# A change to a kernel

A Trainium2 kernel in raw Bass. Each change is traced through the code before it is run; then its result is given, and at the end why.

## The inputs

From the reference program:

~~~python
kernel_name = 'mk_macaron_d4_jaxref_r8_7e680e'
~~~

The reference program's inputs, by name, type and shape:

~~~text
L0_attn_x: float32 [4, 1024, 128]
L0_attn_Wq: float32 [128, 128]
L0_attn_Wk: float32 [128, 128]
L0_attn_Wv: float32 [128, 128]
L0_attn_Wfc: float32 [128, 128]
L0_ffn_router_w: float32 [8, 128]
L0_ffn_w1: float32 [8, 512, 128]
L0_ffn_b1: float32 [8, 512]
L0_ffn_w2: float32 [8, 128, 512]
L0_ffn_b2: float32 [8, 128]
L1_attn_w_qkv: float32 [128, 384]
L1_attn_w_out: float32 [128, 128]
L1_attn_b_out: float32 [128]
L1_ffn_w_gate: int32 [384, 128]
L1_ffn_w_up: int32 [384, 128]
L1_ffn_w_down: int32 [128, 384]
L2_attn_Wq: float32 [128, 128]
L2_attn_bq: float32 [128]
L2_attn_Wk: float32 [128, 128]
L2_attn_bk: float32 [128]
L2_attn_Wv: float32 [128, 128]
L2_attn_bv: float32 [128]
L2_attn_gamma: float32 []
L2_ffn_router_w: float32 [128, 8]
L2_ffn_router_b: float32 [8]
L2_ffn_w1: float32 [8, 128, 512]
L2_ffn_b1: float32 [8, 512]
L2_ffn_w2: float32 [8, 512, 128]
L2_ffn_b2: float32 [8, 128]
L3_attn_time_maa_x: float32 [128]
L3_attn_time_maa_w: float32 [128]
L3_attn_time_maa_k: float32 [128]
L3_attn_time_maa_v: float32 [128]
L3_attn_time_maa_r: float32 [128]
L3_attn_time_maa_g: float32 [128]
L3_attn_time_maa_w1: float32 [128, 160]
L3_attn_time_maa_w2: float32 [5, 32, 128]
L3_attn_time_decay: float32 [128]
L3_attn_time_decay_w1: float32 [128, 64]
L3_attn_time_decay_w2: float32 [64, 128]
L3_attn_time_faaaa: float32 [16, 8]
L3_attn_W_r: float32 [128, 128]
L3_attn_W_k: float32 [128, 128]
L3_attn_W_v: float32 [128, 128]
L3_attn_W_g: float32 [128, 128]
L3_attn_W_o: float32 [128, 128]
L3_attn_ln_gamma: float32 [128]
L3_attn_ln_beta: float32 [128]
L3_ffn_W_r: float32 [128, 128]
L3_ffn_W_k: float32 [128, 128]
L3_ffn_W_v: float32 [128, 128]
L3_ffn_mu_r: float32 [128]
L3_ffn_mu_k: float32 [128]
~~~

## The kernel

This version passes the check below. Parts that the changes do not touch are left out, as marked.

~~~python
from contextlib import ExitStack
import numpy as np
import concourse.bass as bass
import concourse.mybir as mybir
F32 = mybir.dt.float32
BF16 = mybir.dt.bfloat16
I32 = mybir.dt.int32
U32 = mybir.dt.uint32
ALU = mybir.AluOpType
ACT = mybir.ActivationFunctionType
AX = mybir.AxisListType
P = 128
B, S, D = 4, 1024, 128
T = B * S
CH = 512
TPC = CH // P
NCH = T // CH
E = 8
FF = 512
# ... lines 20 to 27 left out
ROWS = E * REGION
# ... lines 29 to 32 left out
def need(eng, sem, count):
    if isinstance(count, int) and count <= 0:
        return
    eng.wait_ge(sem, count)
def bcast(ap, shape):
    return ap.broadcast_to(shape)
def per_token(ap, n):
    return bcast(ap[:].rearrange("p (t a) -> p t a", a=1), [P, TPC, n])
class Chain:
    def __init__(self, eng, sem, start):
        self.eng, self.sem, self.count = eng, sem, start
    def then(self, ins):
        ins.then_inc(self.sem, 1)
        self.count = self.count + 1
    def wait(self):
        need(self.eng, self.sem, self.count)
# ... lines 49 to 56 left out
    def sem(self, name):
        self.sems.append(self.nc.alloc_semaphore(name))
        return self.sems[-1]
# ... lines 60 to 66 left out
def open_net(nc, st, ins):
    n = Net()
    n.ins = ins
    def sb(name, shape, dt=F32):
        return st.enter_context(nc.sbuf_tensor(name, shape, dt))
# ... lines 72 to 92 left out
    n.bank = [st.enter_context(nc.psum_tensor(f"bank{i}", [P, 512], F32)) for i in range(8)]
# ... lines 94 to 97 left out
    n.L1_wv, n.L1_wout, n.L1_bout = sb("L1_wv", [P, D]), sb("L1_wout", [P, D]), sb("L1_bout", [P, D])
# ... lines 99 to 108 left out
class Norm:
    def __init__(self, nc, st, net, tag, dest, route, across=False, settled=False, joint=False, deep=False):
        self.across, self.settled, self.joint = across, settled, joint
        def sb(name, shape, dt=F32):
            return st.enter_context(nc.sbuf_tensor(f"{tag}_norm_{name}", shape, dt))
        def sem(name):
            return st.sem(f"{tag}_norm_{name}")
        self.nc, self.net, self.dest, self.route = nc, net, dest, route
# ... lines 117 to 135 left out
        self.turned, self.kept, self.x_whole = sem("turned"), sem("kept"), sem("x_whole")
# ... lines 137 to 146 left out
            self.over = sb("over", [P, E, NTT])
# ... lines 148 to 224 left out
    def pick(self, dve, c, bias):
# ... lines 226 to 228 left out
        def first_of(logits, top, found, one):
# ... lines 230 to 292 left out
        nc, net = self.nc, self.net
# ... lines 294 to 393 left out
        nc, net = self.nc, self.net
# ... lines 395 to 413 left out
    def keep(self, act, c, spread=True):
# ... lines 415 to 417 left out
        if self.route:
# ... lines 419 to 422 left out
            self.nc.scalar.activation(rows[:, :, :, D], self.view(self.net.back_row, c, TOPK).rearrange("p t k -> p k t"),
                                      ACT.Copy).then_inc(self.doubled, 1)
        else:
            self.nc.scalar.activation(self.view(self.dest, c), self.tbank[:].rearrange("p (t d) -> p t d", d=D),
                                      ACT.Copy).then_inc(self.kept, 1)
# ... lines 428 to 460 left out
def is_first(c):
    return isinstance(c, int) and c == 0
# ... lines 463 to 468 left out
def load_stage(nc, net, router):
    ins = net.ins
    with Scope(nc) as st:
        norm = Norm(nc, st, net, "ln0", net.xnT[0], True, joint=True)
# ... lines 473 to 477 left out
        first = [(net.ident, ins["ident"]), (net.rconst, ins["rconst"]), (net.L0_rw, ins["L0_rw"]), (net.tri, ins["tri"]),
# ... lines 479 to 513 left out
        def _(act):
            act.wait_ge(first_loaded, 16 * len(first))
# ... lines 516 to 542 left out
        def _(pe):
            pe.wait_ge(first_loaded, 16 * len(first))
# ... lines 545 to 557 left out
        def _(dve):
            dve.wait_ge(first_loaded, 16 * len(first))
# ... lines 560 to 579 left out
def moe_stage(nc, net, tag, layer, func, dest):
    with Scope(nc) as st:
        norm = Norm(nc, st, net, tag, dest, False) if dest is not None else None
        part = Part(nc, st, tag)
# ... lines 584 to 593 left out
        fetched = [part.sem(f"y_fetched{n}") for n in range(2)]
# ... lines 595 to 607 left out
        def _(sp):
            for i in range(SLOTS):
                if i % GROUP == 0:
                    first = slot_values(sp, net.slot_row, i, ROWS - P)
                need(sp, y_kept, i - RING + 1)
                sp.dma_start(xr[:, i % RING, :], net.xs_rows[bass.ds(first[i % GROUP], P), :]).then_inc(loaded[i % RING], 16)
# ... lines 614 to 618 left out
            for c in range(NCH if norm else 0):
                need(sp, combined, c - 1)
                sp.dma_start(yg[:, c % 2, :].rearrange("p (t r) -> p t r", t=TPC),
                             back[:, c * TPC:(c + 1) * TPC, :]).then_inc(fetched[c % 2], 16)
        @block.tensor
        def _(pe):
            def turn(i):
                pe.wait_ge(loaded[i % RING], 16 * (i // RING + 1))
                need(pe, xT_kept, i - 1)
                nc.tensor.transpose(tbank[i % 2][:, 0:P], xr[:, i % RING, 0:D], net.ident[:]).then_inc(turned, 1)
# ... lines 629 to 636 left out
            def down(i, first):
# ... lines 638 to 642 left out
                ins.then_inc(y_ready, 1)
            turn(0)
            turn(1)
            for s in range(SLOTS + 2):
# ... lines 647 to 651 left out
                if i >= 0:
                    if i % GROUP == 0:
                        first = slot_values(pe, net.slot_w, i, (E - 1) * FF)
# ... lines 655 to 658 left out
        def _(act):
            def prepare(i):
                need(act, hid_ready, i - WRING + 1)
                nc.scalar.activation(wr[:, i % WRING, :], w1[:, bass.ds(first[i % GROUP], FF)], ACT.Copy).then_inc(w_kept, 1)
                act.wait_ge(turned, i + 1)
                nc.scalar.activation(xT[:, i % 3, :], tbank[i % 2][:, 0:P], ACT.Copy).then_inc(xT_kept, 1)
            first = slot_values(act, net.slot_w, 0, (E - 1) * FF)
            prepare(0)
            prepare(1)
            for i in range(SLOTS):
                if i + 2 < SLOTS:
                    if (i + 2) % GROUP == 0:
                        first = slot_values(act, net.slot_w, i + 2, (E - 1) * FF)
# ... lines 672 to 687 left out
        def _(dve):
# ... lines 689 to 705 left out
            def keep_y(i):
                dve.wait_ge(bias_gated, i + 1)
                dve.wait_ge(y_ready, i + 1)
# ... lines 709 to 717 left out
            at = {}
# ... lines 719 to 727 left out
            def combine(c):
                x = norm.view(net.x, c)
                y = yg[:, c % 2, :].rearrange("p (t k d) -> p k t d", t=TPC, k=TOPK)
                dve.wait_ge(fetched[c % 2], 16 * (c // 2 + 1))
# ... lines 732 to 745 left out
H = 16
HD = D // H
class Part:
    def __init__(self, nc, st, tag):
        self.nc, self.st, self.tag = nc, st, tag
    def sb(self, name, shape, dt=F32):
        return self.st.enter_context(self.nc.sbuf_tensor(f"{self.tag}_{name}", shape, dt))
    def sem(self, name):
        return self.st.sem(f"{self.tag}_{name}")
class Returned:
    BUFS = 3
    def __init__(self, nc, st, net, tag, dest, bank, across=False):
        self.nc, self.net = nc, net
        part = Part(nc, st, tag + "_in")
        self.norm = Norm(nc, st, net, tag + "_in", dest, False, across=across, deep=True)
        self.norm.tbank = bank
        self.kept = self.norm.kept
        self.y = part.sb("y_back", [P, self.BUFS, TPC * TOPK * D])
        self.fetched = [part.sem(f"y_fetched{n}") for n in range(self.BUFS)]
# ... lines 765 to 767 left out
    def fetch(self, sp, c):
        rows = self.net.y_rows[0:Y_SPARE, :].rearrange("(t p k) d -> p t (k d)", p=P, k=TOPK)
        need(sp, self.combined, c - self.BUFS + 1)
        sp.dma_start(self.y[:, c % self.BUFS, :].rearrange("p (t r) -> p t r", t=TPC),
                     self.norm.view3(rows, c)).then_inc(self.fetched[c % self.BUFS], 16)
    def pair_sum(self, pool, c):
        y = self.pairs(c)
        pool.wait_ge(self.fetched[c % self.BUFS], 16 * (c // self.BUFS + 1))
# ... lines 776 to 783 left out
def head_mix_stage(nc, net, tag, src, dest, router):
    with Scope(nc) as st:
        norm = Norm(nc, st, net, tag, dest, True)
        part = Part(nc, st, tag)
# ... lines 788 to 792 left out
        top, den, rden = part.sb("top", [P, 2, H]), part.sb("den", [P, 2, H]), part.sb("rden", [P, 2, H])
        mixed_tiles, mixT = part.sb("mixed", [P, 2, CH]), part.sb("mixT", [P, CH])
        (qkv_ready, kv_kept, qk_done, s_ready, logit_ready, exp_ready, pv_done, sum_ready, mixed, own, mix_turned,
         mixT_kept, y_ready, y_added) = (part.sem(k) for k in (
             "qkv_ready", "kv_kept", "qk_product_done", "score_ready", "logit_ready", "exp_ready", "pv_product_done",
             "sum_ready", "tile_mixed", "dve_step", "mix_turned", "mixT_kept", "y_ready", "y_added"))
        qkv_bank, s_bank, m_bank, y_bank = net.bank[0:2], net.bank[2:4], net.bank[4:6], net.bank[6]
# ... lines 800 to 809 left out
        def _(pe):
# ... lines 811 to 837 left out
            def project(c):
# ... lines 839 to 842 left out
                ins.then_inc(y_ready, 1)
            qkv(0)
            for n in range(-3, NTT):
# ... lines 846 to 855 left out
                if after == 2:
                    pe.wait_ge(y_added, c)
# ... lines 858 to 866 left out
            pe.wait_ge(y_added, c + 1)
# ... lines 868 to 870 left out
        def _(act):
            def keep(n):
                at = D if is_summed(n) else 2 * D
                act.wait_ge(qkv_ready, n + 1)
                need(act, mixed, n - KV + 1)
                nc.scalar.activation(kv[:, n % KV, :], qkv_bank[n % 2][:, at:at + 2 * D], ACT.Copy).then_inc(kv_kept, 1)
            def exp(n):
# ... lines 878 to 883 left out
                nc.scalar.activation(prob_of(n), logit[:, n % 2, :], ACT.Exp, scale=HD ** -0.5).then_inc(exp_ready, 1)
            def keep_mix(c):
                need(act, y_ready, c)
                act.wait_ge(mix_turned, c + 1)
                nc.scalar.activation(mixT[:], y_bank[:], ACT.Copy).then_inc(mixT_kept, 1)
# ... lines 889 to 911 left out
        def _(pool):
            def times_values(n):
                a = summed_before(n)
                pool.wait_ge(exp_ready, n + 1)
# ... lines 916 to 919 left out
                nc.gpsimd.tensor_tensor(prod_pv[:, a % 2, :].rearrange("p (t h d) -> p t h d", h=H, d=HD),
                                        bcast(p.rearrange("p t (h z) -> p t h z", z=1), shape),
                                        bcast(v.rearrange("p (t z) d -> p t z d", z=1), shape), ALU.mult).then_inc(pv_done, 1)
# ... lines 923 to 936 left out
        def _(dve):
            STEPS = 3
            chain = Chain(dve, own, 0)
            def times_keys(n):
                dve.wait_ge(kv_kept, n + 1)
                need(dve, s_ready, n - QK + 1)
                at = D if is_summed(n) else 0
                shape = [P, HD, H, H]
                q, k = grid(qkv_bank[n % 2][:, 0:D], H), grid(kv[:, n % KV, at:at + D], H)
                nc.vector.tensor_tensor(prod_qk[:, n % QK, :].rearrange("p (d h t) -> p d h t", h=H, t=H),
                                        bcast(q.rearrange("p d (h z) -> p d h z", z=1), shape),
                                        bcast(k.rearrange("p (d z) t -> p d z t", z=1), shape), ALU.mult).then_inc(qk_done, 1)
            def below_top(n):
# ... lines 950 to 953 left out
                chain.wait()
# ... lines 955 to 957 left out
            def share(n):
                dve.wait_ge(exp_ready, n + 1)
                chain.then(nc.vector.tensor_reduce(den[:, n % 2, :], grid(prob_of(n), H), AX.X, ALU.add))
                chain.wait()
                chain.then(nc.vector.reciprocal(rden[:, n % 2, :], den[:, n % 2, :]))
            def scale(n):
                c, i = divmod(n, TPC)
                need(dve, mix_turned, c - 1)
                chain.wait()
                nc.vector.tensor_tensor(grid(mixed_tiles[:, c % 2, i * P:(i + 1) * P], HD), grid(m_bank[n % 2][:, 0:D], HD),
                                        bcast(grid(rden[:, n % 2, :], 1), [P, H, HD]), ALU.mult).then_inc(mixed, 1)
# ... lines 969 to 974 left out
            def sum_values(n):
                chain.wait()
                chain.then(nc.vector.tensor_reduce(m_bank[n % 2][:, 0:D], own_pv[:].rearrange("p (m t) -> p m t", t=H),
                                                   AX.X, ALU.add))
            def add(c):
                x = net.x[:, c * CH:(c + 1) * CH]
                dve.wait_ge(y_ready, c + 1)
                nc.vector.tensor_tensor(x, x, y_bank[:], ALU.add).then_inc(y_added, 1)
                dve.wait_ge(y_added, c + 1)
# ... lines 984 to 1017 left out
def swiglu_stage(nc, net, tag, src, dest, router, preload=(), after_experts=False):
    with Scope(nc) as st:
        norm = Norm(nc, st, net, tag, dest, router is not None, joint=router is not None)
        router = router or Router()
        part = Part(nc, st, tag)
# ... lines 1023 to 1027 left out
        gu_ready, silu_ready, h_ready, y_ready, y_added = (
            part.sem(k) for k in ("gate_up_ready", "silu_ready", "h_ready", "y_ready", "y_added"))
# ... lines 1030 to 1041 left out
        def _(pe):
# ... lines 1043 to 1050 left out
            def down(c):
# ... lines 1052 to 1057 left out
                ins.then_inc(y_ready, 1)
# ... lines 1059 to 1136 left out
        def _(dve):
# ... lines 1138 to 1142 left out
            def add(c):
                x = net.x[:, bass.ds(c * CH, CH)]
                dve.wait_ge(y_ready, c + 1)
                nc.vector.scalar_tensor_tensor(x, net.bank[4][:], 0.5, x, ALU.mult, ALU.add).then_inc(y_added, 1)
                dve.wait_ge(y_added, c + 1)
            def body(c, depth):
                before, gates = depth > 0, depth > 1 and norm.route
# ... lines 1150 to 1190 left out
HPB = S // CH
TPB = S // P
# ... lines 1193 to 1197 left out
GROUP_ROWS = P // 2
QRING = 4
HRING = 2 * QRING
LEAD = 3
MROWS = 3
VCOL = 32
HEADS_SUMMED = 3
SUM_COLS = HEADS_SUMMED * (HD + 1)
def slot(t, h, start, rows):
    at = (h % 2) * GROUP_ROWS + start
# ... lines 1208 to 1210 left out
    for parts, t, runs in ((q_parts, net.Q, Q_RUNS), (k_parts, net.K, K_RUNS)):
        for at, count, p, step in runs:
# ... lines 1213 to 1215 left out
def rope_stage(nc, net, tag, src, q_parts, k_parts):
    with Scope(nc) as st:
        part = Part(nc, st, tag)
# ... lines 1219 to 1223 left out
        set_up, heads_clear, qk_ready, v_ready, turned = (
            part.sem(k) for k in ("set_up", "heads_clear", "qk_ready", "v_ready", "turned"))
# ... lines 1226 to 1228 left out
        stored = [part.sem(f"parts_stored{hf}") for hf in range(HPB)]
# ... lines 1230 to 1234 left out
        def _(sp):
# ... lines 1236 to 1247 left out
            for hf in range(HPB):
                sp.wait_ge(stored[hf], 16 * 2 * NPART * B)
# ... lines 1250 to 1263 left out
        def _(act):
            def body(c, b, hf):
                need(act, stored[hf], 16 * 2 * NPART * b)
                for p in range(NPART):
                    for w in "qk":
                        act.wait_ge(part_in[w], c * NPART + p + 1)
                        nc.scalar.activation(split[w][:, hf, p, :], full[w][:, p, :], ACT.Copy).then_inc(part_out[w], 1)
                    if p == 0:
# ... lines 1272 to 1275 left out
                        nc.scalar.activation(v, net.bank[4][:].rearrange("p (t h d) -> p t h d", h=H, d=HD),
                                             ACT.Copy).then_inc(v_kept, 1)
# ... lines 1278 to 1293 left out
        def _(dve):
            def body(c, b, hf):
                pos = slice(hf * CH, (hf + 1) * CH)
                for n, w in enumerate("qk"):
                    dve.wait_ge(qk_ready, 4 * c + 2 * n + 2)
                    nc.vector.tensor_tensor(rot[w][:], net.bank[2 * n][:], cos[:, pos], ALU.mult)
                    nc.vector.tensor_tensor(rot2[w][:], net.bank[2 * n + 1][:], sin[:, pos], ALU.mult).then_inc(turned, 1)
                    need(dve, part_out[w], NPART * c)
                    dve.wait_ge(turned, 2 * c + n + 1)
# ... lines 1303 to 1306 left out
                                            ALU.subtract).then_inc(part_in["q"], 1)
            batches(dve, body)
def attention_stage(nc, net, tag, dest, q_parts, k_parts, router):
    with Scope(nc) as st:
        assert router is None
        norm = Norm(nc, st, net, tag, dest, False)
        part = Part(nc, st, tag)
        RING = 5
        PAIRS = TPB // 2
        AHEAD = H - 2
        NMRING = 2
        SPANS = (3, 3, 3, 3, 2, 2)
        V1 = HD + 1
        pT = part.sb("pT", [P, RING, S])
        mx = part.sb("mx", [P, 2, TPB, HPB])
# ... lines 1322 to 1328 stand in the diff
        o = part.sb("o", [P, 2, TPB, D])
        oT = part.sb("oT", [P, S])
        loaded = net.heads_loaded
# ... lines 1332 to 1341 stand in the diff
        nm_rows = small_bank[0:TPB, 0:P]
        gather_bank = small_bank[:, P:P + TPC * HPB * SUM_COLS]
        block = st.block()
        first_of = [sum(SPANS[:g]) for g in range(len(SPANS))]
        def span(h):
            g = max(g for g in range(len(SPANS)) if first_of[g] <= h)
            return g, h - first_of[g], SPANS[g]
        def opens(h):
            return span(h)[1] == 0
        def closes(h):
            g, at, size = span(h)
            return at == size - 1
        def closed(u):
            if u < 0:
                return 0
            b, h = divmod(u, H)
            return b * len(SPANS) + span(h)[0] + (1 if closes(h) else 0)
        def ahead(b, h):
            if h < H:
                return b, h
            return None if is_last(b, B) else (b + 1, h - H)
        def before(b, h):
            if h > 0:
                return b, h - 1
            return None if is_first(b) else (b - 1, H - 1)
        def chunk(b, hf):
            return b * HPB + hf
# ... lines 1369 to 1371 left out
        def _(sp):
# ... lines 1373 to 1377 left out
            def body(b):
                for h in range(H):
                    rows(b, h)
                    fetched = ahead(b, h + HRING - 1)
                    if fetched:
                        need(sp, s_ready, (b * H + h) * TPB * HPB)
                        load_head(net, sp, q_parts, k_parts, *fetched)
# ... lines 1385 to 1390 left out
            for n in range(HRING):
                sp.wait_ge(loaded[n], 16 * NLOADS * B * H // HRING)
            for n in range(2):
                sp.wait_ge(m_rows[n], 16 * MROWS * B * H // 2)
        @block.tensor
        def _(pe):
            def big(b, h, qt, hf):
                if qt == 0 and hf == 0:
                    pe.wait_ge(loaded[h % HRING], (b * (H // HRING) + h // HRING + 1) * 16 * NLOADS)
                n = ((b * H + h) * TPB + qt) * HPB + hf
                need(pe, a_used, n - 2)
                nc.tensor.matmul(a_bank[n % 3][:], slot(net.Q, h, 0, KROWS)[:, qt * P:(qt + 1) * P],
                                 slot(net.K, h, 0, KROWS)[:, hf * CH:(hf + 1) * CH], start=True, stop=True).then_inc(a_ready, 1)
            def turn(b, h):
# ... lines 1405 to 1411 stand in the diff
                    pe.wait_ge(m_rows[h % 2], (b * (H // 2) + h // 2 + 1) * 16 * MROWS)
                n = ((b * H + h) * TPB + kt) * HPB + hf
                need(pe, exp_ready, n - 3 + 1)
                nc.tensor.matmul(s_bank[n % 3][:], slot(net.K, h, 0, KROWS + MROWS)[:, kt * P:(kt + 1) * P],
                                 slot(net.Q, h, 0, KROWS + MROWS)[:, hf * CH:(hf + 1) * CH],
                                 start=True, stop=True).then_inc(s_ready, 1)
            def pv(b, h, pair):
                if pair == 0:
                    pe.wait_ge(v_ready, b * H + h + 1)
                    need(pe, sums_kept, closed(b * H + h - 1))
                pe.wait_ge(exp_ready, ((b * H + h) * TPB + 2 * pair + 2) * HPB)
                for odd in range(2):
                    kt = 2 * pair + odd
                    for hf in range(HPB):
                        at = (odd * HPB + hf) * VCOL
                        ins = nc.tensor.matmul(pv_bank[at:at + VCOL, :], vb[:, h, kt, :],
                                               pT[:, p_at(b, h, kt), hf * CH:(hf + 1) * CH],
                                               start=(opens(h) and pair == 0), stop=(closes(h) and pair == PAIRS - 1),
                                               skip_group_check=True)
                ins.then_inc(pv_step, 1)
            def gather(b, h):
                u = b * H + h
                done = closed(u)
# ... lines 1435 to 1441 stand in the diff
                for i in range(TPC):
                    ins = nc.tensor.matmul(gather_bank[:, i * W:(i + 1) * W], sums[:, i * P:(i + 1) * P],
                                           pv_sel[:], start=True, stop=True)
                ins.then_inc(gathered, 1)
            def turn_o(b, hf):
                for i in range(TPC):
                    ins = nc.tensor.transpose(y_bank[:, i * P:(i + 1) * P], o[:, b % 2, i * HPB + hf, :], net.ident[:])
                ins.then_inc(o_turned, 1)
            def project(b, hf):
                pe.wait_ge(oT_kept, chunk(b, hf) + 1)
                for i in range(TPC):
                    t = slice(hf * CH + i * P, hf * CH + (i + 1) * P)
                    ins = nc.tensor.matmul(y_bank[:, i * P:(i + 1) * P], oT[:, t], net.L1_wout[:], start=True, stop=True)
# ... lines 1455 to 1462 stand in the diff
                if h in (5, 7):
                    norm.turn(pe, chunk(b, h // 7))
            def end_taken(b, h):
# ... lines 1466 to 1472 stand in the diff
                if is_first(b):
                    for h in range(LEAD):
                        for qt in range(TPB):
                            for hf in range(HPB):
                                big(b, h, qt, hf)
                        if h == 0:
                            turn(b, h)
                for h in range(H):
                    fetched, last, turned = ahead(b, h + LEAD), before(b, h), ahead(b, h + 1)
                    for kt in range(TPB):
                        for hf in range(HPB):
                            if fetched:
                                big(*fetched, kt, hf)
                            small(b, h, kt, hf)
                        if kt == 1:
                            if last:
                                pv(*last, PAIRS - 1)
                            if not is_first(b) and h > 0:
                                end_taken(b - 1, h - 1)
                            if turned:
                                turn(*turned)
                        if kt >= 3 and kt % 2 == 1:
                            pv(b, h, (kt - 3) // 2)
                        if kt == 4 and last and closes(last[1]):
                            gather(*last)
# ... lines 1498 to 1502 left out
            for h in range(H):
                end_of_sequence(B - 1, h)
                end_taken(B - 1, h)
        @block.scalar
        def _(act):
            def exp(b, h, kt):
                n = (b * H + h) * TPB + kt
                need(act, pv_step, (n - RING) // 2 + 1)
                for hf in range(HPB):
                    act.wait_ge(s_ready, n * HPB + hf + 1)
                    nc.scalar.activation(pT[:, p_at(b, h, kt), hf * CH:(hf + 1) * CH], s_bank[(n * HPB + hf) % 3][:], ACT.Exp,
                                         scale=HD ** -0.5).then_inc(exp_ready, 1)
            def rounded(b, h, n):
                u = b * H + h
                if n == 0:
                    act.wait_ge(nm_turned, u + 1)
                    nc.scalar.activation(rem[:, 0, :], nm_rows, ACT.Copy).then_inc(round_step, 1)
                    need(act, m_rows[h % 2], (b * (H // 2) + h // 2) * 16 * MROWS)
                else:
                    act.wait_ge(rem_step, 2 * u + n)
                ins = nc.scalar.activation(mparts[:, h % 2, n, :], rem[:, n, :] if n else nm_rows, ACT.Copy)
                ins.then_inc(m_ready if n == 2 else round_step, 1)
            def evacuate(b, h):
                done = closed(b * H + h)
# ... lines 1527 to 1537 stand in the diff
                if kt == 0 and h in (6, 8):
                    norm.keep(act, chunk(b, h // 8), spread=False)
            def body(b):
                if is_first(b):
                    for n in range(3):
                        rounded(b, 0, n)
                for h in range(H):
                    last, turned = before(b, h), ahead(b, h + 1)
                    for kt in range(TPB):
                        exp(b, h, kt)
                        if kt == 1 and last and closes(last[1]):
# ... lines 1549 to 1558 stand in the diff
        @block.gpsimd
        def _(pool):
            def remainders(b, h):
                u = b * H + h
                for n in range(2):
                    pool.wait_ge(round_step, 3 * u + 2 + n)
                    nc.gpsimd.tensor_tensor(rem[:, n + 1, :], rem[:, n, :], mparts[:, h % 2, n, :],
                                            ALU.subtract).then_inc(rem_step, 1)
            def copy_v(b, h):
# ... lines 1568 to 1573 stand in the diff
            def body(b):
                if is_first(b):
                    nc.gpsimd.memset(vb[:], 0.0).then_inc(v_clear, 1)
                    pool.wait_ge(v_clear, 1)
                    for h in range(3):
                        copy_v(b, h)
                    remainders(b, 0)
# ... lines 1581 to 1595 stand in the diff
            def largest(b, h, qt):
                v = b * H + h
                for hf in range(HPB):
                    n = (v * TPB + qt) * HPB + hf
                    dve.wait_ge(a_ready, n + 1)
                    nc.vector.tensor_reduce(mx[:, h % 2, qt, hf:hf + 1], a_bank[n % 3][:], AX.X, ALU.max).then_inc(a_used, 1)
                if qt == TPB - 1:
# ... lines 1603 to 1637 stand in the diff
                if qt == 1 and h in (4, 6):
                    norm.apply(dve, chunk(b, h // 6))
            def body(b):
                if is_first(b):
                    for h in range(LEAD):
# ... lines 1643 to 1658 stand in the diff
NEXP = 8
PW = 2 * P + 2
DEN_EPS = 1e-6
class Powers:
    def __init__(self, nc, net, part):
        self.nc, self.net = nc, net
        self.gamma = part.sb("gamma", [P, NEXP])
        self.bits, self.nbits = part.sb("bits", [P, NEXP, PW]), part.sb("nbits", [P, NEXP, PW])
        self.causal, self.factor = part.sb("causal", [P, P]), part.sb("factor", [P, PW])
        self.loaded, self.step = part.sem("power_loads"), part.sem("power_step")
    def load(self, sp):
        ins = self.net.ins
        for t, src in ((self.bits[:], ins["bits"]), (self.nbits[:], ins["nbits"]), (self.causal[:], ins["causal"]),
                       (self.gamma[:, 0:1], ins["gamma"].partition_broadcast(P))):
            sp.dma_start(t, src).then_inc(self.loaded, 16)
        sp.wait_ge(self.loaded, 64)
    def squares(self, dve):
        step = Chain(dve, self.step, 0)
        dve.wait_ge(self.loaded, 64)
        step.then(self.nc.vector.memset(self.net.power[:], 1.0))
        for k in range(1, NEXP):
            before = self.gamma[:, k - 1:k]
            step.then(self.nc.vector.tensor_tensor(self.gamma[:, k:k + 1], before, before, ALU.mult))
# ... lines 1682 to 1695 left out
def decay_stage(nc, net, tag, src, dest, router):
    with Scope(nc) as st:
        norm = Norm(nc, st, net, tag, dest, True, across=True, joint=True)
        part = Part(nc, st, tag)
# ... lines 1700 to 1704 left out
        den, rden, y = part.sb("den", [P, B]), part.sb("rden", [P, B]), part.sb("y", [P, B, D])
# ... lines 1706 to 1812 left out
        def _(dve):
# ... lines 1814 to 1842 left out
            def divide(n):
# ... lines 1844 to 1888 left out
def rwkv_ffn_stage(nc, net, tag, src, dest, weights, out=None):
    with Scope(nc) as st:
        norm = Norm(nc, st, net, tag, dest, False) if dest is not None else None
        part = Part(nc, st, tag)
# ... lines 1893 to 1895 left out
        late_clear, late_kept, folded, k_ready, r_ready, acted, squared, y_ready, y_added, x_whole, stored = (
            part.sem(k) for k in ("late_clear", "late_kept", "folded", "k_ready", "r_ready", "acted", "squared", "y_ready",
                                  "y_added", "x_whole_here", "stored"))
        k_bank, r_bank, y_bank = (net.bank[0], net.bank[3]), (net.bank[1], net.bank[4]), (net.bank[2], net.bank[7])
# ... lines 1900 to 1902 left out
        def _(sp):
# ... lines 1904 to 1907 left out
            else:
                dst = out.rearrange("(t p) d -> p t d", p=P)
                x = net.x[:].rearrange("p (t d) -> p t d", d=D)
                for c in range(NCH):
                    sp.wait_ge(x_whole, c + 1)
# ... lines 1913 to 1915 left out
        def _(pe):
            def keys(c):
# ... lines 1918 to 1926 left out
                pe.wait_ge(late_kept, c // HPB + 1)
                for i in range(TPC):
                    at = c * CH + i * P
                    before = late[:, c // HPB % 2, :] if begins and i == 0 else src[:, at - 1:at + P - 1]
# ... lines 1931 to 1934 left out
            def values(c):
# ... lines 1936 to 1940 left out
                ins.then_inc(y_ready, 1)
# ... lines 1942 to 1952 left out
        def _(act):
            def first_tile_late(c):
# ... lines 1955 to 1958 left out
                nc.scalar.activation(late[:, c // HPB % 2, 1:P], src[:, c * CH:c * CH + P - 1], ACT.Copy).then_inc(late_kept, 1)
# ... lines 1960 to 1999 left out
        def _(dve):
# ... lines 2001 to 2011 left out
            def add(c):
                x = net.x[:, c * CH:(c + 1) * CH]
                dve.wait_ge(acted, 2 * c + 2)
                dve.wait_ge(y_ready, c + 1)
                nc.vector.tensor_tensor(gated[:, c % 2, :], y_bank[c % 2][:], sig[:, c % 2, :], ALU.mult).then_inc(y_added, 1)
                dve.wait_ge(y_added, c + 1)
                nc.vector.scalar_tensor_tensor(x, gated[:, c % 2, :], 0.5, x, ALU.mult, ALU.add).then_inc(x_whole, 1)
            fold()
            for c in range(-2, NCH + 2):
# ... lines 2021 to 2030 left out
                if 0 <= c - 1 < NCH:
                    add(c - 1)
                    if norm:
                        dve.wait_ge(x_whole, c)
# ... lines 2035 to 2041 left out
        self.net = net
# ... lines 2043 to 2057 left out
    def wait(self, eng):
        eng.wait_ge(self.loads, 16 * len(self.mats))
def time_mix_stage(nc, net, tag, src, dest, weights):
    with Scope(nc) as st:
        norm = Norm(nc, st, net, tag, dest, False)
        part = Part(nc, st, tag)
        W, K, V, R, G = range(NMIX)
        xx, x3 = part.sb("xx", [P, CH]), part.sb("x_first_mix", [P, CH])
# ... lines 2066 to 2091 left out
        w_bank, out_bank, y_bank = net.bank[1], net.bank[6], net.bank[7]
# ... lines 2093 to 2099 left out
        def _(pe):
            weights.wait(pe)
            def hidden(c):
                pe.wait_ge(x3_ready, c + 1)
                need(pe, k_kept, c)
                nc.tensor.matmul(k_bank[:], w1[:, 0:P], x3[:], start=True, stop=True).then_inc(m_ready, 1)
                need(pe, v_kept, c)
                nc.tensor.matmul(v_bank[0:TM, :], w1[:, P:P + TM], x3[:], start=True, stop=True).then_inc(m_ready, 1)
# ... lines 2108 to 2163 left out
            for c in range(NCH):
                last = c - 1
# ... lines 2166 to 2202 left out
        def _(act):
# ... lines 2204 to 2220 left out
            def keep(c, dst, bank, ready, kept):
                act.wait_ge(ready, c + 1)
                nc.scalar.activation(dst[:], bank[:], ACT.Copy).then_inc(kept, 1)
            def squares(c):
                act.wait_ge(yc_ready, c + 1)
                nc.scalar.activation(yc[:], y_bank[:], ACT.Copy).then_inc(yc_kept, 1)
                nc.scalar.activation(sq[:], y_bank[:], ACT.Square).then_inc(sq_ready, 1)
# ... lines 2228 to 2243 left out
            for c in range(NCH):
                last = c - 1
# ... lines 2246 to 2285 left out
        def _(dve):
            weights.wait(dve)
            chain = Chain(dve, own, 0)
            def tokens(c):
                return src[:, c * CH:(c + 1) * CH]
            def first_mix(c):
# ... lines 2292 to 2299 left out
                chain.wait()
                nc.vector.scalar_tensor_tensor(x3[:], xx[:], vec["maa_x"], cur, ALU.mult, ALU.add).then_inc(x3_ready, 1)
            def mix(c, f):
# ... lines 2303 to 2307 left out
                chain.wait()
# ... lines 2309 to 2320 left out
            def step(c, j):
# ... lines 2322 to 2325 left out
                if j == 0:
                    dve.wait_ge(wd_ready, c + 1)
                    chain.wait()
# ... lines 2329 to 2345 left out
            def add(c):
                x = net.x[:, c * CH:(c + 1) * CH]
                dve.wait_ge(out_ready, c + 1)
                nc.vector.tensor_tensor(x, x, out_bank[:], ALU.add).then_inc(out_added, 1)
# ... lines 2350 to 2353 left out
            for c in range(NCH):
                last = c - 1
# ... lines 2356 to 2387 left out
        part = Part(nc, st, tag)
        q_parts, k_parts = (nc.dram_tensor(f"{tag}_{w}_parts", [NPART, P, T], BF16, kind="Internal").ap() for w in "qk")
        net.heads_loaded = [part.sem(f"heads_loaded{n}") for n in range(HRING)]
        net.v1 = part.sb("v1", [P, T // P, H * (HD + 1)])
        net.Q, net.K = part.sb("Q", [P, QRING, S], BF16), part.sb("K", [P, QRING, S], BF16)
# ... lines 2393 to 2395 left out
    net.cos, net.sin = (st.enter_context(nc.sbuf_tensor(k, [P, S], F32)) for k in ("cos", "sin"))
    return (net.cos, net.ins["cos"]), (net.sin, net.ins["sin"])
def build(nc, ins, out):
    with Scope(nc) as st:
        net = open_net(nc, st, ins)
# ... lines 2401 to 2403 left out
        net.w1 = experts.enter_context(nc.sbuf_tensor("w1", [P, E, FF], F32))
        net.bs = experts.enter_context(nc.sbuf_tensor("bs", [P, E, BCOLS], F32))
        net.w2 = experts.enter_context(nc.sbuf_tensor("w2", [P, E, FC, D], F32))
# ... lines 2407 to 2421 left out
        for n, stage in enumerate(stages[:STAGES]):
            if n == 5:
                tables.close()
            if n == 9:
                experts.close()
                last = TimeMixWeights(nc, net, Part(nc, st.enter_context(Scope(nc)), "mix3"))
# ... lines 2428 to 2432 left out
def lay_out(inputs):
# ... lines 2434 to 2455 left out
    turned = (np.arange(H)[:, None] * HD + half[None, :]).reshape(-1)
# ... lines 2457 to 2518 left out
~~~

## The check

Each version is built for the chip and then run in the instruction-level simulator with its race detector on. The run must end, and the outputs must be finite and agree with the reference within bounds. A version can fail by a data race, a semaphore race, a deadlock, NaN or inf, wrong values, a read of memory that it has not written, or a refusal by the build. The simulator fills memory that was never written with NaN and refuses most reads of bytes that still belong to an earlier tile. The race detector takes semaphore waits and drains, with what follows from them, as order. Queue order serves between TensorE's matmuls and transposes, except in the row-tile case below; on another engine it does not order a compute instruction's write after an earlier compute instruction's read, whatever the distance. It also counts as data races, when nothing orders them, two engines on one PSUM bank and 32-partition quadrant, reads included; two matmuls from different row tiles of one tiling mode into one bank and quadrant; and two Pool instructions in which different Q7 cores both read or both write the same 16 partitions, the cores being counted from each operand's start partition. A wait on an engine's compute instruction covers its earlier compute instructions. Most reads of SBUF or PSUM bytes last written under another tensor's name are refused, padding included.

## Change 1, to the kernel above

~~~diff
--- before.py
+++ after.py
@@ -1322,7 +1322,7 @@
         nm = part.sb("nm", [P, NMRING, TPB])
         rem = part.sb("m_rem", [TPB, 3, P])
         mparts = part.sb("m_parts", [TPB, 2, 3, P], BF16)
-        rd = part.sb("rden", [P, 2, TPB, HEADS_SUMMED])
+        pvs = part.sb("pv_sums", [P, TPC * HPB * SUM_COLS])
         vb = part.sb("vb", [P, H, TPB, VCOL])
         sums = part.sb("sums", [P, CH])
         pv_sel = part.sb("pv_sel", [P, HPB * SUM_COLS])
@@ -1332,10 +1332,10 @@
         m_rows = [part.sem(f"m_rows{n}") for n in range(2)]
         experts = part.sem("experts_loaded")
         (sel_loaded, v_clear, v_ready, a_ready, a_used, nm_ready, nm_turned, m_ready, s_ready, exp_ready, pv_step, sums_kept,
-         gathered, o_ready, round_step, rem_step, over_step, o_turned, oT_kept, y_ready, y_added) = (part.sem(k) for k in (
+         gathered, pv_taken, o_ready, round_step, rem_step, o_turned, oT_kept, y_ready, y_taken, y_added) = (part.sem(k) for k in (
              "sel_loaded", "v_clear", "v_ready", "a_ready", "a_used", "nm_ready", "nm_turned", "m_ready", "s_ready",
-             "exp_ready", "pv_step", "sums_kept", "gathered", "o_ready", "round_step", "rem_step", "over_step", "o_turned",
-             "oT_kept", "y_ready", "y_added"))
+             "exp_ready", "pv_step", "sums_kept", "gathered", "pv_taken", "o_ready", "round_step", "rem_step", "o_turned",
+             "oT_kept", "y_ready", "y_taken", "y_added"))
         a_bank, s_bank = net.bank[0:3], net.bank[3:6]
         pv_bank, small_bank = net.bank[6], net.bank[7]
         norm.tbank = y_bank = small_bank
@@ -1405,7 +1405,7 @@
                 v = b * H + h
                 pe.wait_ge(nm_ready, v + 1)
                 need(pe, m_ready, v)
-                need(pe, o_ready, closed(v - 3))
+                need(pe, pv_taken, closed(v - 3))
                 nc.tensor.transpose(nm_rows, nm[:, v % NMRING, :], net.ident[:]).then_inc(nm_turned, 1)
             def small(b, h, kt, hf):
                 if kt == 0 and hf == 0:
@@ -1435,7 +1435,7 @@
                 if done == 1:
                     pe.wait_ge(sel_loaded, 16)
                 pe.wait_ge(sums_kept, done)
-                need(pe, o_ready, done - 1)
+                need(pe, pv_taken, done - 1)
                 if ahead(b, h + 2):
                     pe.wait_ge(round_step, (u + 2) * 3 + 2)
                 W = HPB * SUM_COLS
@@ -1455,8 +1455,9 @@
                 ins.then_inc(y_ready, 1)
             def end_of_sequence(b, h):
                 if h in (0, 1, 2, 3, 5, 7):
-                    pe.wait_ge(o_ready, closed(min((b + 1) * H + h, B * H) - 1))
+                    pe.wait_ge(pv_taken, closed(min((b + 1) * H + h, B * H) - 1))
                 if h in (0, 1):
+                    pe.wait_ge(o_ready, closed((b + 1) * H - 1))
                     turn_o(b, h)
                 if h in (2, 3):
                     project(b, h - 2)
@@ -1466,7 +1467,7 @@
                 if h in (0, 1):
                     pe.wait_ge(oT_kept, chunk(b, h) + 1)
                 if h in (2, 3):
-                    pe.wait_ge(y_added, chunk(b, h - 2) + 1)
+                    pe.wait_ge(y_taken, chunk(b, h - 2) + 1)
                 if h in (5, 7):
                     pe.wait_ge(norm.kept, chunk(b, h // 7) + 1)
             def body(b):
@@ -1527,11 +1528,20 @@
                 act.wait_ge(pv_step, (b * H + h + 1) * PAIRS)
                 need(act, gathered, done - 1)
                 nc.scalar.activation(sums[:], pv_bank[:], ACT.Copy).then_inc(sums_kept, 1)
+            def take_sums(b, h):
+                done = closed(b * H + h)
+                act.wait_ge(gathered, done)
+                need(act, o_ready, done - 1)
+                nc.scalar.activation(pvs[:], gather_bank, ACT.Copy).then_inc(pv_taken, 1)
             def end_of_sequence(b, h, kt):
+                if kt == 0 and h in (3, 4):
+                    c = chunk(b, h - 3)
+                    act.wait_ge(y_ready, c + 1)
+                    nc.scalar.activation(oT[:, (h - 3) * CH:(h - 2) * CH], y_bank[:], ACT.Copy).then_inc(y_taken, 1)
                 if kt == 0 and h in (1, 2):
                     c = chunk(b, h - 1)
                     act.wait_ge(o_turned, c + 1)
-                    need(act, y_ready, c - 1)
+                    need(act, y_added, c - 1)
                     nc.scalar.activation(oT[:, (h - 1) * CH:h * CH], y_bank[:], ACT.Copy).then_inc(oT_kept, 1)
                 if kt >= 4 and h in (4, 6):
                     norm.spread_tile(act, chunk(b, h // 6), kt - 4)
@@ -1549,10 +1559,13 @@
                             evacuate(*last)
                         if kt in (2, 3, 4) and turned:
                             rounded(*turned, kt - 2)
+                        if kt == 5 and last and closes(last[1]):
+                            take_sums(*last)
                         if not is_first(b):
                             end_of_sequence(b - 1, h, kt)
             every_sequence(body)
             evacuate(B - 1, H - 1)
+            take_sums(B - 1, H - 1)
             for h in range(H):
                 for kt in range(TPB):
                     end_of_sequence(B - 1, h, kt)
@@ -1568,6 +1581,25 @@
                 need(pool, pv_step, ((b - 1) * H + h + 1) * PAIRS)
                 nc.gpsimd.tensor_copy(vb[:, h, :, span(h)[1] * V1:(span(h)[1] + 1) * V1],
                                       net.v1[:, bass.ds(b * TPB, TPB), h * (HD + 1):(h + 1) * (HD + 1)]).then_inc(v_ready, 1)
+            def over(b, h):
+                g, at, size = span(h)
+                pool.wait_ge(pv_taken, closed(b * H + h))
+                if g == 0:
+                    need(pool, o_turned, (b - 1) * HPB)
+                pv = pvs[:].rearrange("p (t s e) -> p t s e", s=HEADS_SUMMED, e=V1)[:, :, 0:size]
+                first = first_of[g] * HD
+                nc.gpsimd.tensor_tensor(o[:, b % 2, :, first:first + size * HD].rearrange("p t (s d) -> p t s d", d=HD),
+                                        pv[:, :, :, 0:HD], bcast(pv[:, :, :, HD:HD + 1], [P, TPB, size, HD]),
+                                        ALU.divide).then_inc(o_ready, 1)
+            def add(b, h):
+                c = chunk(b, h - 3)
+                x = net.x[:, bass.ds(c * CH, CH)]
+                x3 = x.rearrange("p (t d) -> p t d", d=D)
+                b_out = bcast(net.L1_bout[:].rearrange("p (a d) -> p a d", a=1), [P, TPC, D])
+                pool.wait_ge(y_taken, c + 1)
+                nc.gpsimd.tensor_tensor(x, x, oT[:, (h - 3) * CH:(h - 2) * CH], ALU.add).then_inc(y_added, 1)
+                pool.wait_ge(y_added, c + 1)
+                nc.gpsimd.tensor_tensor(x3, x3, b_out, ALU.add).then_inc(norm.x_whole, 1)
             def end_of_sequence(b, h):
                 if h in (3, 5):
                     norm.rstd_pow(pool, chunk(b, h // 5))
@@ -1581,15 +1613,22 @@
                     for h in range(3, AHEAD):
                         copy_v(b, h)
                 for h in range(H):
-                    turned, copied = ahead(b, h + 1), ahead(b, h + AHEAD)
+                    turned, copied, last = ahead(b, h + 1), ahead(b, h + AHEAD), before(b, h)
+                    if not is_first(b) and h in (3, 4):
+                        add(b - 1, h)
                     if turned:
                         remainders(*turned)
+                    if last and closes(last[1]):
+                        over(*last)
                     if not is_first(b):
                         end_of_sequence(b - 1, h)
                     if copied:
                         copy_v(*copied)
             every_sequence(body)
+            over(B - 1, H - 1)
             for h in range(H):
+                if h in (3, 4):
+                    add(B - 1, h)
                 end_of_sequence(B - 1, h)
         @block.vector
         def _(dve):
@@ -1603,35 +1642,8 @@
                     need(dve, nm_turned, v - 1)
                     dve.wait_ge(a_used, (v + 1) * TPB * HPB)
                     nc.vector.tensor_reduce(nm[:, v % NMRING, :], mx[:, h % 2], AX.X, ALU.max, negate=True).then_inc(nm_ready, 1)
-            def over(b, h):
-                g, at, size = span(h)
-                done = closed(b * H + h)
-                chain = Chain(dve, over_step, done - 1)
-                dve.wait_ge(gathered, done)
-                if g == 0:
-                    need(dve, o_turned, (b - 1) * HPB)
-                pv = gather_bank.rearrange("p (t s e) -> p t s e", s=HEADS_SUMMED, e=V1)[:, :, 0:size]
-                rden = rd[:, g % 2, :, 0:size]
-                chain.then(nc.vector.reciprocal(rden, pv[:, :, :, HD]))
-                chain.wait()
-                first = first_of[g] * HD
-                nc.vector.tensor_tensor(o[:, b % 2, :, first:first + size * HD].rearrange("p t (s d) -> p t s d", d=HD),
-                                        pv[:, :, :, 0:HD],
-                                        bcast(rden.rearrange("p t (s a) -> p t s a", a=1), [P, TPB, size, HD]),
-                                        ALU.mult).then_inc(o_ready, 1)
             def end_of_sequence(b, h, qt):
-                if qt == 0 and h in (3, 4):
-                    c = chunk(b, h - 3)
-                    x = net.x[:, bass.ds(c * CH, CH)]
-                    dve.wait_ge(y_ready, c + 1)
-                    nc.vector.tensor_tensor(x, x, y_bank[:], ALU.add).then_inc(y_added, 1)
-                if qt == 1 and h in (3, 4):
-                    c = chunk(b, h - 3)
-                    x3 = net.x[:, bass.ds(c * CH, CH)].rearrange("p (t d) -> p t d", d=D)
-                    b_out = bcast(net.L1_bout[:].rearrange("p (a d) -> p a d", a=1), [P, TPC, D])
-                    dve.wait_ge(y_added, c + 1)
-                    nc.vector.tensor_tensor(x3, x3, b_out, ALU.add).then_inc(norm.x_whole, 1)
-                if qt == 2 and h in (3, 4):
+                if qt == 4 and h in (3, 4):
                     c = chunk(b, h - 3)
                     dve.wait_ge(norm.x_whole, c + 1)
                     norm.stats(dve, c)
@@ -1643,16 +1655,13 @@
                         for qt in range(TPB):
                             largest(b, h, qt)
                 for h in range(H):
-                    fetched, last = ahead(b, h + LEAD), before(b, h)
+                    fetched = ahead(b, h + LEAD)
                     for qt in range(TPB):
                         if fetched:
                             largest(*fetched, qt)
-                        if qt == 5 and last and closes(last[1]):
-                            over(*last)
                         if not is_first(b):
                             end_of_sequence(b - 1, h, qt)
             every_sequence(body)
-            over(B - 1, H - 1)
             for h in range(H):
                 for qt in range(TPB):
                     end_of_sequence(B - 1, h, qt)
~~~

### Trace

1. The hunks in order.
- 1322: `rd` goes; `pvs` [P, TPC*HPB*SUM_COLS] comes.
- 1332: `over_step` goes; `pv_taken` and `y_taken` come.
- 1405, 1435: PE `turn` and `gather` wait on `pv_taken` instead of `o_ready`, bank 7.
- 1455, 1466: PE end of sequence waits `pv_taken`, plus `o_ready` before `turn_o`; `end_taken` waits `y_taken`.
- 1527: ACT gains `take_sums` (bank 7 to `pvs`) and a copy of `y_bank` into `oT`; the `oT_kept` copy waits `y_added` instead of `y_ready`.
- 1549: `take_sums` is called at kt 5 and after the loop.
- 1568, 1581: Pool gains `over` (divide into `o`) and `add` (`net.x`).
- 1603, 1643: DVE loses both; the stats move from qt 2 to qt 4.

2. Shapes and names. H=16, HD=8, V1=9, SUM_COLS=27, so `pvs` has 4*2*27 = 216 columns. `gather_bank` is columns 128 to 344 of bank 7, also 216. The view "(t s e)" gives 8 x 3 x 9. The two semaphore lists match position by position: gathered, pv_taken, o_ready, round_step, rem_step, o_turned, oT_kept, y_ready, y_taken, y_added. SBUF grows by 864 - 192 = 672 bytes per partition. The base total cannot be formed, and the growth is small.

3. Does the full copy pick up unwritten PSUM? `gather` writes four blocks with W = 2*27 = 54 columns, covering all 216. In spans of size 2 the third slot comes from `vb` columns cleared by `memset(vb[:], 0.0)`, so it is finite, and `over` reads only 0:size. All 216 columns are written before `gathered`, on which `take_sums` waits.

4. `pvs` between ACT and Pool. Read after write: Pool does `wait_ge(pv_taken, closed(...))`. Write after read: ACT does `need(act, o_ready, done - 1)`. For head 2, done=1 and no wait is needed; for head 5, done=2 waits for the first `over`; for head 15 of the last sequence, done=24 waits for 23. Each closing head increments each semaphore once. Closed.

5. Bank 7 between PE and ACT. In step s, `turn(s+1)` comes at kt 1 and `gather(s-1)` at kt 4. The next turn has v=s+2 and needs `pv_taken` closed(s-1), exactly that gather's take. With s=3: gather of head 2, then turn of head 5, closed(2)=1. The gather itself waits `round_step` (u+2)*3+2. `rounded` adds three per head, the first two being both reads of `nm_rows`, so those reads are done. DVE no longer reads bank 7 in the printed lines, and the Trainium skill's PSUM page forbids Pool from touching it; `over` and `add` read `pvs` and `oT`, which are SBUF. Closed.

6. `y_bank` at the end of a sequence. PE h=2 runs `project(b,0)`; ACT at step 3, kt 0, waits `y_ready` c+1 and copies. PE at step 3, kt 1, runs `end_taken(b,2)`, waiting `y_taken` c+1, before `turn`. `project(b,1)` at h=3 follows that, and ACT step 4 takes it. Could a non-closing step overwrite `nm_rows` under ACT's read? If the omitted call site is after kt 5, `small` at kt 5, hf 1 has waited for exp_ready covering kt 4, issued after `rounded` n=0. A wait on an engine's compute instruction covers its earlier compute instructions. The exact call site is in omitted lines 1498 to 1502. The old DVE `over` also came at qt 5, after `largest(fetched, 5)`, which needs PE's big at kt 5, so a position before kt 5 would already have blocked the passing version.

7. `oT` reused as staging. At h=3 ACT writes oT[:, 0:512] after `y_ready`, so PE's project has finished reading that half. Pool reads it after `y_taken`. The next write is the `oT_kept` copy of chunk c, which waits `y_added` c-1, covering chunks up to c-2, the last user of that half. For c=2: `y_added` >= 1, chunk 0. For c=7: >= 6, chunk 5. `y_added` implies `y_taken` and `y_ready`, so the dropped wait is covered. At h=4 the other half is taken after project 1. Closed.

8. `o`. Pool writes o[:, b%2]; PE reads it in `turn_o` after `o_ready` closed((b+1)*16-1) = 6(b+1), every group of the sequence. The reverse is `need(pool, o_turned, (b-1)*HPB)` at g=0: for b=2 it waits 2, both turns of sequence 0. Later groups follow that wait in Pool's program. Closed.

9. `net.x`. `add` updates x with `y_added`, waits `y_added` c+1, then adds the bias and increments `x_whole`. The GPSIMD page of the Trainium skill says successive Pool instructions are not a barrier across cores; here the wait stands between them and both span partitions 0 to 127. DVE stats wait `x_whole` c+1. The order is 3 then 4, so c runs 0,1,2,... in counter order.

10. Operands of the divide. Both inputs and the output are SBUF fp32 with three free dims [8, size, 8]; the denominator has a zero-step last dim, as the former multiply's second input had. The denominator is a sum of exponentials, positive. The Trainium skill does not say whether `ALU.divide` is barred from a Pool tensor_tensor, so this legality rests on the builder.

11. Can the in-order programs form a cycle? Step s, head 2 closing (s=3): ACT kt 0 takes y and then evacuates at kt 1. Pool `add` needs only the kt 0 copy, then `remainders(4)` feeds `rounded` at kt 3 and 4. PE gathers at kt 4 after ACT's kt 1 `sums_kept` and kt 2 round. ACT's exp at kt 5 needs PE's small at kt 5, which follows the gather without needing `pv_taken`. ACT then takes the sums, Pool divides, and `rstd_pow` waits for DVE stats.
DVE at qt 4 waits `x_whole`, fed by Pool's `add`, which precedes `over`. No edge goes back. Does moving the stats hurt `apply` at step 4, qt 1? Pool's `rstd_pow` of step 3 precedes Pool's step 4, and its stats come from DVE step 3, so it closes.

12. Sequence boundary. At step 0 of b+1, Pool divides head 15 after `remainders`, without needing PE's end. PE's `end_of_sequence(b,0)` then waits `pv_taken` and `o_ready` 6(b+1). Pool's earlier `copy_v(b,15)` waits an already issued pv. Could `copy_v` at step 1 of the new sequence, head 15, stall Pool? Its pv's last pair is issued by PE at step 0, kt 1. Closed.

13. Tail. ACT: `evacuate`, `take_sums` (done=24), then the h loop. Pool: `over`, then `add` at 3 and 4 before `rstd_pow` at 3 and 5. PE waits closed(min(64+h,64)-1) = 24, and `end_taken(3,2)` waits `y_taken` 7, then 8. ACT supplies 7 at h=3 and 8 at h=4, where PE's project 1 needs only the former. DVE waits `x_whole` 7 and 8. All counts are met.

14. No fault was found. The riskiest access is the ACT read of `gather_bank` against PE's next `turn` in bank 7, closed by `need(pe, pv_taken, closed(v - 3))`. The remaining doubt is the Pool divide and the unseen call site. The forecast is that the version passes.

Verdict before the run: it passes the check (chance of passing: 85 in 100).

### Result

The version was refused by the build.

~~~text
AssertionError: tensor_tensor on nc.gpsimd: divide with in0 dt.float32, in1 dt.float32 and out dt.float32 has no Pool-engine datapath: with a floating-point out the Pool engine runs only pow, or add, subtract and mult on floating-point inputs (neuron-cc: NCC_IBIR766 "the Pool engine only supports pow/add/subtract/mult for float TensorTensor", or NCC_IXCG966 / NCC_IXCG083 when in0 is a 32- or 64-bit integer); use nc.vector.tensor_tensor
  line 1627, in _: every_sequence(body)
  line 458, in every_sequence: body(b)
  line 1622, in body: over(*last)
  line 1591, in over: nc.gpsimd.tensor_tensor(o[:, b % 2, :, first:first + size * HD].rearrange("p t (s d) -> p t s d", d=HD),
~~~

## Trying a fix

The build refuses the `nc.gpsimd.tensor_tensor` in Pool's new `over`: `ALU.divide` with float32 inputs and output has no Pool datapath; only pow, add, subtract and mult do. The old DVE `over` took a `reciprocal` and multiplied; change 1 fused both into one divide when it moved the work. Step 10 left this legality open. The other new Pool arithmetic, both instructions of `add`, uses `ALU.add` and is allowed. A repair can take the inverse sums from a legal engine before a Pool `ALU.mult`. DVE can invert the sum columns of `pvs` in place, after `pv_taken`, and signal Pool through `over_step`. The wide multiply stays on Pool, and bank 7 is still freed by the ACT copy. Moving all of `over` back would undo more than the fault.

~~~diff
--- before.py
+++ after.py
@@ -1340,4 +1340,5 @@
         pv_bank, small_bank = net.bank[6], net.bank[7]
         norm.tbank = y_bank = small_bank
+        over_step = part.sem("over_step")
         nm_rows = small_bank[0:TPB, 0:P]
         gather_bank = small_bank[:, P:P + TPC * HPB * SUM_COLS]
@@ -1584,5 +1585,5 @@
             def over(b, h):
                 g, at, size = span(h)
-                pool.wait_ge(pv_taken, closed(b * H + h))
+                pool.wait_ge(over_step, closed(b * H + h))
                 if g == 0:
                     need(pool, o_turned, (b - 1) * HPB)
@@ -1591,5 +1592,5 @@
                 nc.gpsimd.tensor_tensor(o[:, b % 2, :, first:first + size * HD].rearrange("p t (s d) -> p t s d", d=HD),
                                         pv[:, :, :, 0:HD], bcast(pv[:, :, :, HD:HD + 1], [P, TPB, size, HD]),
-                                        ALU.divide).then_inc(o_ready, 1)
+                                        ALU.mult).then_inc(o_ready, 1)
             def add(b, h):
                 c = chunk(b, h - 3)
@@ -1643,4 +1644,9 @@
                     dve.wait_ge(a_used, (v + 1) * TPB * HPB)
                     nc.vector.tensor_reduce(nm[:, v % NMRING, :], mx[:, h % 2], AX.X, ALU.max, negate=True).then_inc(nm_ready, 1)
+            def invert(b, h):
+                size = span(h)[2]
+                dve.wait_ge(pv_taken, closed(b * H + h))
+                den = pvs[:].rearrange("p (t s e) -> p t s e", s=HEADS_SUMMED, e=V1)[:, :, 0:size, HD]
+                nc.vector.reciprocal(den, den).then_inc(over_step, 1)
             def end_of_sequence(b, h, qt):
                 if qt == 4 and h in (3, 4):
@@ -1656,11 +1662,14 @@
                             largest(b, h, qt)
                 for h in range(H):
-                    fetched = ahead(b, h + LEAD)
+                    fetched, last = ahead(b, h + LEAD), before(b, h)
                     for qt in range(TPB):
                         if fetched:
                             largest(*fetched, qt)
+                        if qt == 5 and last and closes(last[1]):
+                            invert(*last)
                         if not is_first(b):
                             end_of_sequence(b - 1, h, qt)
             every_sequence(body)
+            invert(B - 1, H - 1)
             for h in range(H):
                 for qt in range(TPB):
~~~

Pool now multiplies, which the message allows. `pv_taken` orders ACT's copy before the reciprocal, `over_step` orders that before Pool, and ACT's `o_ready` wait protects `pvs` from the next copy. DVE waits at qt 5, after the `largest` that PE's kt 5 needs, so no cycle is seen. Both counts end at 24. No SBUF is added beyond change 1, only one semaphore. The remaining risk is SBUF space or a left-out call site that the refusal hid. Chance of passing: 82 in 100.

The patched version passed the check.

The run confirms that the build accepts `ALU.mult` on Pool and that the in-place reciprocal with `over_step` is ordered for the simulator; the patched version was not run on a chip. The patch cures the fault. It gives up a part of the change: DVE again takes the small reciprocal, and Pool's `over` now waits for DVE. The multiply stays on Pool, and ACT still empties bank 7. The printed code shows no other divide on Pool.

## Why change 1 failed

The deciding rule comes from the build's message and concerns the operation alone: a Pool tensor_tensor with a floating-point out has no divide. `part.sb` makes `pvs` and `o` with the default `F32`, so the rule applies. No schedule or semaphore is involved. Before the change, these lines were safe because DVE ran a `reciprocal` and then `ALU.mult`, and they asked no engine for a divide.

On a chip. The build refuses this version, so no program exists and nothing reaches a chip.

The trace in hindsight. Step 10 is where the forecast went wrong. It reached the very instruction and noted fp32 operands, but left the legality of `ALU.divide` to the builder, and step 14 carried that on as a "remaining doubt" under a forecast of a pass. A nonzero denominator and fitting shapes were checked, while the operation itself stayed open.

The printed code gave a cue. The old code spent a `reciprocal`, a `chain.wait()` and a multiply. The Pool tensor_tensor calls printed before the change use `ALU.mult` and `ALU.subtract`, and the new `add` uses `ALU.add`. `ALU.divide` stands nowhere else in the printed code, on any engine. That does not prove a refusal, but it made this line riskier than the bank 7 read that step 14 named.

The handover in step 4 holds, and the patched version still rests on it: ACT waits for `o_ready` of the previous group before it writes `pvs` again. That one wait now covers DVE's reciprocal as well as Pool's read, because `over` follows `over_step`.

To carry over. When a change moves floating-point elementwise work from DVE to Pool, check the ALU operation itself, as well as memory, dtype and order: by this message a Pool tensor_tensor with a floating-point out takes only pow, or add, subtract and mult on floating-point inputs, so a divide stays off it.
